# A change to a kernel

A Trainium2 kernel in Tile. Each change is traced through the code before it is run; then its result is given, and at the end why.

## The inputs

The reference program's inputs, by name, type and shape:

~~~text
x: float32 [2, 1024, 256]
cond_2048: float32 [2, 512]
cond_1024: float32 [2, 256]
mask_BxS_ik0: int32 [2, 1024]
mask_BxS_ff1: float32 [2, 1024]
L0_cond_ln_g: float32 [256]
L0_cond_ln_b: float32 [256]
L0_cond_ada_w: float32 [768, 512]
L0_cond_ada_b: float32 [768]
L0_cond_in_proj_w: float32 [1024, 256]
L0_cond_conv_w: float32 [512, 4]
L0_cond_conv_b: float32 [512]
L0_cond_x_proj_w: float32 [96, 512]
L0_cond_dt_proj_w: float32 [512, 64]
L0_cond_dt_proj_b: float32 [512]
L0_cond_A_log: float32 [512, 16]
L0_cond_D_param: float32 [512]
L0_cond_out_proj_w: float32 [256, 512]
L1_cond_norm1_g: float32 [256]
L1_cond_norm1_b: float32 [256]
L1_cond_norm2_g: float32 [256]
L1_cond_norm2_b: float32 [256]
L1_cond_Wx: float32 [512, 256]
L1_cond_bx: float32 [512]
L1_cond_Wz: float32 [512, 256]
L1_cond_bz: float32 [512]
L1_cond_Wf: float32 [256, 512]
L1_cond_bf: float32 [256]
L1_cond_Wada: float32 [768, 512]
L1_cond_bada: float32 [768]
L1_cond_Wc1: float32 [512, 512]
L1_cond_bc1: float32 [512]
L1_cond_Wc2: float32 [512, 512]
L1_cond_bc2: float32 [512]
L1_cond_Wdbc1: float32 [96, 512]
L1_cond_Wdt1: float32 [512, 64]
L1_cond_bdt1: float32 [512]
L1_cond_Alog1: float32 [512, 16]
L1_cond_Dp1: float32 [512]
L1_cond_Wdbc2: float32 [96, 512]
L1_cond_Wdt2: float32 [512, 64]
L1_cond_bdt2: float32 [512]
L1_cond_Alog2: float32 [512, 16]
L1_cond_Dp2: float32 [512]
L2_cond_norm_scale: float32 [256]
L2_cond_norm_bias: float32 [256]
L2_cond_Wq: float32 [256, 256]
L2_cond_bq: float32 [256]
L2_cond_Wk: float32 [256, 256]
L2_cond_bk: float32 [256]
L2_cond_Wv: float32 [256, 256]
L2_cond_bv: float32 [256]
L2_cond_film_emb_W: float32 [512, 512]
L2_cond_film_emb_b: float32 [512]
L2_cond_film_norm_scale: float32 [256]
L2_cond_film_norm_bias: float32 [256]
L2_cond_film_out_W: float32 [256, 256]
L2_cond_film_out_b: float32 [256]
L3_cond_norm_w: float32 [256]
L3_cond_norm_b: float32 [256]
L3_cond_q_w: float32 [256, 256]
L3_cond_q_b: float32 [256]
L3_cond_k_w: float32 [256, 256]
L3_cond_k_b: float32 [256]
L3_cond_v_w: float32 [256, 256]
L3_cond_v_b: float32 [256]
L3_cond_emb_w: float32 [512, 512]
L3_cond_emb_b: float32 [512]
L3_cond_sb_norm_w: float32 [256]
L3_cond_sb_norm_b: float32 [256]
L3_cond_out_w: float32 [256, 256]
L3_cond_out_b: float32 [256]
~~~

## The kernel

This version passes the check below. Parts that the changes do not touch are left out, as marked.

~~~python
from contextlib import ExitStack
import concourse.bass as bass
import concourse.tile as tile
from concourse import mybir
from concourse._compat import with_exitstack
from concourse.bass import ts
from concourse.bass_utils import run_bass_kernel_spmd
from concourse.masks import make_identity
F32 = mybir.dt.float32
I32 = mybir.dt.int32
AF = mybir.ActivationFunctionType
ALU = mybir.AluOpType
AX = mybir.AxisListType
B, T, D, DI, N, R = 2, 1024, 256, 512, 16, 64
H, DH = 16, 16
P = 128
NT = T // P
NS, DS = 4, 32
# ... lines 19 to 24 stand in the diff
    ("ln_g0", 2), ("ln_b0", 2), ("ada_b0", 4), ("conv_w", 16), ("conv_b", 4),
    ("dt_b0", 4), ("D0", 4), ("Alog0", 64),
    ("n2g", 2), ("n2b", 2), ("bx", 4), ("bz", 4), ("bc1", 4), ("bc2", 4),
    ("dt_b1", 4), ("dt_b2", 4), ("D1", 4), ("D2", 4), ("Alog1", 64), ("Alog2", 64),
    ("ng2", 2), ("nb2", 2), ("bk2", 2), ("emb_b2", 4), ("fg2", 2), ("fb2", 2),
    ("ng3", 2), ("nb3", 2), ("bq3", 4), ("bk3", 4), ("emb_b3", 4), ("fg3", 2), ("fb3", 2),
    ("mask3", 16),
):
    _COLS[_name] = (_NCOLS, _n)
    _NCOLS += _n
_ROWS = {n: i for i, n in enumerate(("bf1", "bq2", "bv2", "bo2", "bv3", "bo3"))}
@with_exitstack
def kernel_body(ctx: ExitStack, tc: tile.TileContext, a: dict, out: bass.AP):
    nc = tc.nc
# ... lines 39 to 45 stand in the diff
    home = [act]
    def abuf(shape=(P, T), dtype=F32):
        return home[0].tile(list(shape), dtype, tag="act", name="act_t")
    wides = []
    def wide(tag="wide"):
        bufs = {"dA": 2, "ys": 1, "wide": 3}[tag]
        return wides[-1].tile([P, T], F32, tag=tag, name=f"{tag}_t", bufs=bufs)
    def bank():
        return psC.tile([P, 512], F32, tag="bank", name="bank_t")
    def hb():
# ... lines 56 to 61 stand in the diff
    nc.sync.dma_start(cT, a["condT"])
    mcol_i = const.tile([P, B * NT], I32, tag="mcol_i", name="mcol_i")
    nc.sync.dma_start(mcol_i, a["mask_i_cols"])
    ident = const.tile([P, P], F32, tag="ident", name="ident")
    make_identity(nc, ident)
    ones = const.tile([1, P], F32, tag="ones", name="ones")
    nc.gpsimd.memset(ones, 1.0)
    eps = const.tile([P, 1], F32, tag="eps", name="eps")
    nc.gpsimd.memset(eps, EPS)
    one = const.tile([P, 1], F32, tag="one", name="one")
    nc.gpsimd.memset(one, 1.0)
# ... lines 73 to 86 left out
    fold = const.tile([P, DS], F32, tag="fold", name="fold")
    nc.vector.tensor_reduce(fold, ident.rearrange("p (c n) -> p c n", n=NS), AX.X, ALU.add)
    keep = const.tile([P, B * NT], F32, tag="keep", name="keep")
    nc.vector.tensor_scalar(keep, mcol_i, 1.0, None, ALU.not_equal)
    def col(name, i=0, n=1):
        at, size = _COLS[name]
        assert i + n <= size
        return cols[:, at + i : at + i + n]
    def row(name):
        t = small.tile([1, D], F32, tag="row", name="row", bufs=1)
# ... lines 97 to 99 left out
    for i in range(3):
        t = const.tile([P, 64], F32, tag=f"negA{i}", name=f"negA{i}")
        nc.scalar.activation(t, col(f"Alog{i}", 0, 64), AF.Exp)
        nc.vector.tensor_scalar_mul(t, t, -1.0)
        negA.append(t)
    sc = const.tile([P, 4, B], F32, tag="sc", name="sc")
    nc.scalar.activation(sc, cT, AF.Silu)
    def small_t(shape, tag, bufs=2):
        return small.tile(list(shape), F32, tag=tag, name=tag, bufs=bufs)
    def load_k(name, width):
# ... lines 110 to 116 stand in the diff
        o = const.tile([P, n, B], F32, tag=f"cc_{bias}", name=f"cc_{bias}")
# ... lines 118 to 124 stand in the diff
        nc.vector.tensor_tensor(
            o, ps[:, : n * B].rearrange("p (c b) -> p c b", b=B),
            col(bias, 0, n).unsqueeze(2).to_broadcast([P, n, B]), ALU.add,
        )
        return o
    def cond_rows(w, scb, brow, at, b, name):
# ... lines 131 to 140 stand in the diff
        s = const.tile([P, 2, B], F32, tag=f"{name}s", name=f"{name}s")
        o = const.tile([P, 2, B], F32, tag=f"{name}o", name=f"{name}o")
        for c in range(2):
            nc.vector.tensor_scalar(
                s[:, c, :], mod[:, scale_at + c, :], 1.0, None, ALU.add
            )
            nc.vector.scalar_tensor_tensor(
                o[:, c, :], s[:, c, :], col(bias, c), mod[:, shift_at + c, :], ALU.mult, ALU.add
            )
            nc.vector.tensor_scalar(s[:, c, :], s[:, c, :], col(g, c), None, ALU.mult)
        return s, o
    def spread_cond():
        scb = abuf((P, 4, B, P))
        nc.vector.tensor_copy(scb, sc.unsqueeze(3).to_broadcast([P, 4, B, P]))
# ... lines 155 to 166 stand in the diff
        nc.sync.dma_start(brow, a["ada_row1"])
        w = load_k("ada_w1", 3 * D)
        g1 = abuf((P, 2, D))
        nc.sync.dma_start(g1[:, 0, :], a["norm1_g"].partition_broadcast(P))
        nc.sync.dma_start(g1[:, 1, :], a["norm1_b"].partition_broadcast(P))
        yield
        for b in range(B):
            o = cond_rows(w, scb, brow, 0, b, f"shift1_{b}")
            yield
            s = cond_rows(w, scb, brow, D, b, f"scale1_{b}")
            yield
            cond["gate1"].append(cond_rows(w, scb, brow, 2 * D, b, f"gate1_{b}"))
            t = small_t((P, D), "t")
            nc.gpsimd.tensor_scalar(s, s, 1.0, None, ALU.add)
            nc.gpsimd.tensor_tensor(t, s, g1[:, 1, :], ALU.mult)
            nc.gpsimd.tensor_tensor(o, o, t, ALU.add)
            nc.gpsimd.tensor_tensor(s, s, g1[:, 0, :], ALU.mult)
            cond["s1"].append(s)
            cond["o1"].append(o)
            yield
        for i in (2, 3):
            w = load_k(f"emb_w{i}", 2 * D)
            cond[f"aff{i}"] = affine(
                cond_cols(w, f"emb_b{i}", 4), 0, 2, f"fg{i}", f"fb{i}", f"aff{i}"
            )
            yield
    def weight(name, k, width):
        t = wp.tile([P, k, width], F32, tag=f"w{k * width}", name=f"w_{name}")
        nc.sync.dma_start(t, a[name].rearrange("(k p) m -> p k m", p=P))
        return t
    def weight64(name):
        t = wp.tile([R, DI], F32, tag="dt", name=f"w_{name}")
        nc.sync.dma_start(t, a[name])
        return t
    def positions(src, i):
        return src[ts(i, 512), :].rearrange("(t p) d -> p t d", p=P)
    def pipe(*pairs):
        last = None
        for make, use in pairs:
            if last is not None:
                last[0](last[1])
            last = (use, make())
            yield
        last[0](last[1])
        yield
    def stats(src):
        mv = small_t((P, 4, 2), "mv", 4)
        for j in range(4):
            st = small_t((P, 6), "st", 4)
            nc.vector.bn_stats(st, src[:, j, :])
            nc.vector.bn_aggr(mv[:, j, :], st)
        return mv
    def root(mv):
        r = small_t((P, 4), "rstd", 4)
        nc.scalar.activation(r, mv[:, :, 1], AF.Ln, bias=eps)
        nc.scalar.activation(r, r, AF.Exp, scale=-0.5)
        return r
    def refine(mv, r):
        q = small_t((P, 4), "newt", 4)
        nc.vector.scalar_tensor_tensor(q, mv[:, :, 1], EPS, r, ALU.add, ALU.mult)
        nc.vector.tensor_tensor(q, q, r, ALU.mult)
        nc.vector.tensor_scalar(q, q, -0.5, 1.5, ALU.mult, ALU.add)
        nc.vector.tensor_tensor(r, r, q, ALU.mult)
        nc.vector.scalar_tensor_tensor(q, mv[:, :, 0], -1.0, r, ALU.mult, ALU.mult)
        return q
    def scaled(src, r, q):
        o = abuf((P, 4, D))
        for j in range(4):
            nc.scalar.activation(
                o[:, j, :], src[:, j, :], AF.Identity,
                bias=q[:, j : j + 1], scale=r[:, j : j + 1],
            )
        return o
    def normed(src, res):
        mvs = []
        for t in src:
            mvs.append(stats(t))
            yield
        rs = [root(mv) for mv in mvs]
        yield
        qs = [refine(mv, r) for mv, r in zip(mvs, rs)]
        yield
        for t, r, q in zip(src, rs, qs):
            res.append(scaled(t, r, q))
            yield
    def channels(src, dst, func, scale, bias):
# ... lines 253 to 259 stand in the diff
                dst[c][:, ts(i, 512)], ps, func, bias=bias(c), scale=scale(c)
            )
        return pipe(*(
            (lambda i=i, c=c: turn(i, c), lambda ps, i=i, c=c: take(i, c, ps))
            for i in range(2) for c in range(2)
        ))
    def project(w, wat, src, m, ch):
# ... lines 267 to 304 stand in the diff
    def heads4(w, src):
        pair = [wide() for _ in range(2)]
        for j in range(4):
            r = slice(32 * j, 32 * j + 32)
            nc.tensor.matmul(
                pair[j // 2][:, ts(j % 2, 512)], w(r), src(r), start=True, stop=True
            )
        return pair
    def diag(v, name):
        t = small_t((P, P), name, 1 if name != "dgD" else 2)
        nc.gpsimd.tensor_scalar(t, ident, v, None, ALU.mult)
        return t
    def ssm_inputs(key, u, w_xp, w_dt, dt_b, st):
        dbl = abuf((R + 2 * N, T))
# ... lines 319 to 325 stand in the diff
            return ps
        def take(ch, ps):
            nc.scalar.copy(dbl[:, ts(ch, 512)], ps[: R + 2 * N, :])
        yield from pipe(*(
            (lambda ch=ch: low(ch), lambda ps, ch=ch: take(ch, ps)) for ch in range(2)
        ))
# ... lines 332 to 361 stand in the diff
            nc.sync.dma_start(xt[i], positions(a["x"][b], i))
        w_in = weight("in_w", 2, 2 * DI)
        yield
        o = []
        yield from normed(xt, o)
        xn = [abuf() for _ in range(2)]
        s0, o0 = cond["aff0"]
        yield from channels(
            o, xn, AF.Identity, lambda c: s0[:, c, b : b + 1], lambda c: o0[:, c, b : b + 1]
        )
        w_xp, w_dt = weight("xp_w0", 4, R + 2 * N), weight64("dt_w0")
        u = []
        st["u"] = dbuf((DI, T), f"u0{b}")
# ... lines 375 to 406 stand in the diff
        def one_way(i, st):
            wz = weight(f"c{i}_w", 4, DI)
            w_xp, w_dt = weight(f"xp_w{i}", 4, R + 2 * N), weight64(f"dt_w{i}")
            st["u"] = dbuf((DI, T), f"u{i}{b}")
            z = []
            yield from projected(
                wz, 0, mz, AF.Identity, lambda m: col(f"bc{i}", m), z, True, st["u"]
            )
            yield from ssm_inputs(f"{i}{b}", z, w_xp, w_dt, f"dt_b{i}", st)
        def first():
            xt = [abuf((P, 4, D)) for _ in range(2)]
            for i in range(2):
# ... lines 419 to 425 stand in the diff
                nc.vector.tensor_tensor(v, v, twice(cond["s1"][b], 4), ALU.mult)
                nc.gpsimd.tensor_tensor(v, v, twice(cond["o1"][b], 4), ALU.add)
                yield
            o = []
            yield from normed(skip, o)
            for i, v in enumerate(skip):
                nc.gpsimd.tensor_tensor(v, v, twice(cond["gate1"][b], 4), ALU.mult)
                nc.gpsimd.tensor_tensor(xt[i], xt[i], v, ALU.add)
                nc.sync.dma_start(positions(st1["x"], i), xt[i])
                yield
            xn.extend(abuf() for _ in range(2))
            yield from channels(
                o, xn, AF.Identity, lambda c: col("n2g", c), lambda c: col("n2b", c)
            )
            yield from projected(
                w_xz, DI, xn, AF.Identity, lambda m: col("bz", m), mz
# ... lines 442 to 448 stand in the diff
    def residual(y, w, bias, gate, src, dst):
        def part(v, t2):
            return v[ts(t2, 2 * P), :].rearrange("(t p) d -> p t d", p=P)
        def make(t2):
            xr = small_t((P, 2, D), "xr")
            nc.sync.dma_start(xr, part(src, t2))
            return xr, by_position(w, y, t2, bias)
        def use(t2, v):
            xr, ps = v
            t = small_t((P, 2, D), "t2")
            nc.vector.tensor_tensor(t, ps, twice(gate), ALU.mult)
            nc.gpsimd.tensor_tensor(xr, xr, t, ALU.add)
            nc.sync.dma_start(part(dst, t2), xr)
        return pipe(*(
            (lambda t2=t2: make(t2), lambda v, t2=t2: use(t2, v)) for t2 in range(NT // 2)
        ))
# ... lines 465 to 486 stand in the diff
        def load_bc(self, k):
            for w in range(2):
                t = bcp.tile([P, T], F32, tag="bc", name="bc")
                at = w * N + k * NS
                nc.sync.dma_start(
                    t,
# ... lines 493 to 560 stand in the diff
                nc.vector.tensor_tensor(t, self.ys[d], self.rest[d]["g"], ALU.mult)
                self.res.append(t)
            else:
                if d == 0:
# ... lines 565 to 620 stand in the diff
        for _ in steps:
            pass
    def stylize(b, xb, y, aff, w_o, bias, last):
        s, o = cond[aff]
        hT = [abuf() for _ in range(2)]
        yn = []
        run(normed(y, yn))
        run(channels(
            yn, hT, AF.Silu, lambda c: s[:, c, b : b + 1], lambda c: o[:, c, b : b + 1]
        ))
        for t2 in range(NT // 2):
            ps = by_position(w_o, hT, t2, bias)
            xs = xb[t2 // 2][:, ts(t2 % 2, 2), :]
            nc.vector.tensor_tensor(xs, xs, ps, ALU.add)
# ... lines 635 to 638 left out
    def normed_channels(xb, g, bias):
        xn = [abuf() for _ in range(2)]
        o = []
        run(normed(xb, o))
        run(channels(o, xn, AF.Identity, lambda c: col(g, c), lambda c: col(bias, c)))
        return xn
    def layer2(b, xb, w2):
        xn = normed_channels(xb, "ng2", "nb2")
        mneg_i = abuf((P, T), I32)
        nc.sync.dma_start(mneg_i, a["mask_i"][b].partition_broadcast(P))
        mneg = abuf()
        nc.vector.tensor_scalar(mneg, mneg_i, 1.0, NEG, ALU.is_equal, ALU.mult)
        kp = [abuf((P, 4, D)) for _ in range(2)]
        for c in range(2):
            kT = abuf()
            for ch in range(2):
                nc.vector.scalar_tensor_tensor(
                    kT[:, ts(ch, 512)], project(w2, D, xn, c, ch), col("bk2", c),
                    mneg[:, ts(ch, 512)], ALU.add, ALU.add,
# ... lines 658 to 661 left out
            nc.scalar.activation(kT, kT, AF.Exp, bias=mx, accum_out=sm)
            nc.vector.reciprocal(sm, sm)
            nc.vector.tensor_scalar(kT, kT, sm, None, ALU.mult)
            for i in range(2):
                ps = bank()
                for j in range(4):
                    nc.tensor.transpose(ps[:, ts(j, P)], kT[:, ts(4 * i + j, P)], ident)
                nc.scalar.copy(
# ... lines 670 to 672 left out
        vp = [abuf((P, 4, D)) for _ in range(2)]
        for t2 in range(NT // 2):
            ps = by_position(w2[:, :, 2 * D : 3 * D], xn, t2, r_bv2)
            for i in range(2):
                t = 2 * t2 + i
                nc.vector.tensor_scalar(
                    vp[t // 4][:, t % 4, :], ps[:, i, :],
                    keep[:, b * NT + t : b * NT + t + 1], None, ALU.mult,
                )
        r_bq2 = row("bq2")
        qT = [abuf() for _ in range(2)]
        rq = small.tile([P, NT, H], F32, tag="rq", name="rq")
        for t2 in range(NT // 2):
            ps = by_position(w2[:, :, 0:D], xn, t2, r_bq2)
# ... lines 687 to 691 left out
            nc.vector.tensor_tensor(
                qv, pv, mx.unsqueeze(2).to_broadcast([P, 2 * H, DH]), ALU.subtract
            )
            nc.scalar.activation(q, q, AF.Exp)
            rv = rq[:, ts(t2, 2), :].rearrange("p t h -> p (t h)")
            nc.vector.tensor_reduce(rv, qv, AX.X, ALU.add)
            nc.vector.reciprocal(rv, rv)
            ps = bank()
            for c in range(2):
                for i in range(2):
                    nc.tensor.transpose(ps[:, ts(2 * c + i, P)], q[:, i, ts(c, P)], ident)
            for c in range(2):
                nc.scalar.copy(qT[c][:, ts(t2, 256)], ps[:, ts(c, 256)])
        at = small.tile([P, 2, P], F32, tag="at", name="at")
# ... lines 706 to 730 left out
    def layer3(b, xb, w_qk, w_vo):
        xn = normed_channels(xb, "ng3", "nb3")
# ... lines 733 to 737 left out
        for t2 in range(NT // 2):
# ... lines 739 to 742 left out
            for i in range(2):
                nc.vector.tensor_scalar(
                    v[:, i, :, 0:DH], ps[:, i, :].rearrange("p (h e) -> p h e", e=DH),
                    col("mask3", b * NT + 2 * t2 + i), None, ALU.mult,
                )
            va.append(v)
        ya = []
        for g in range(4):
            qa, ka = abuf(), abuf()
            for ch in range(2):
                nc.scalar.activation(
                    qa[:, ts(ch, 512)], project(w_qk, 0, xn, g, ch), AF.Identity,
                    bias=col("bq3", g),
                )
                ps = bank()
                for k in range(2):
                    nc.tensor.matmul(
                        ps, w_qk[:, k, 512 + g * P : 512 + (g + 1) * P], xn[k][:, ts(ch, 512)],
# ... lines 761 to 763 left out
                nc.scalar.activation(
                    ka[:, ts(ch, 512)], ps, AF.Identity, bias=col("bk3", g)
                )
            mx = abuf((P, NT, P))
# ... lines 768 to 781 left out
            for ch in range(2):
                ps = bank()
                for t in range(4):
                    nc.tensor.transpose(ps[:, ts(t, P)], mx[:, 4 * ch + t, :], ident)
# ... lines 786 to 788 left out
            def scores(step):
                ch, t = divmod(step, NT)
                return heads4(lambda r: ka[r, ts(t, P)], lambda r: qa[r, ts(ch, 512)])
            yg = abuf()
            ahead = scores(0)
            for step in range(2 * NT):
                ch, t = divmod(step, NT)
                if t == 0:
                    av = bank()
                es = [hb() for _ in range(2)]
                for e, ps in zip(es, ahead):
                    nc.scalar.activation(e, ps, AF.Exp)
                if step + 1 < 2 * NT:
                    ahead = scores(step + 1)
                for j in range(4):
                    nc.tensor.matmul(
                        av[32 * j : 32 * j + 32, :],
                        va[t // 2][:, t % 2, 4 * g + j, :], es[j // 2][:, ts(j % 2, 512)],
# ... lines 807 to 810 left out
            ya.append(yg)
        y = [abuf((P, 4, D)) for _ in range(2)]
        for t in range(NT):
            ps = bank()
            for g in range(4):
                nc.tensor.transpose(ps[:, ts(g, P)], ya[g][:, ts(t, P)], ident)
# ... lines 817 to 819 left out
            nc.vector.tensor_tensor(
                y[t // 4][:, t % 4, :].rearrange("p (h e) -> p h e", e=DH),
                pv[:, :, 0:DH], rs.to_broadcast([P, H, DH]), ALU.mult,
            )
        stylize(b, xb, y, "aff3", w_vo[:, :, D:], row("bo3"), True)
    x0 = [dbuf((T, D), f"x0{b}") for b in range(B)]
    x2 = [dbuf((T, D), f"x2{b}") for b in range(B)]
    with ExitStack() as s:
# ... lines 828 to 834 stand in the diff
        s01 = Scan("01", negA[0], "D0", False, True)
        s10 = Scan("10", negA[1], "D1", False, False)
        s20 = Scan("20", negA[2], "D2", True, True, s10)
        s11 = Scan("11", negA[1], "D1", False, False)
        s21 = Scan("21", negA[2], "D2", True, True, s11)
        p00, p01 = layer0(0, s00.st), layer0(1, s01.st)
        p10, p20 = layer1(0, x0[0], s10.st, s20.st)
        p11, p21 = layer1(1, x0[1], s11.st, s21.st)
        later = cond_later()
        def out0(b, y):
            yield from residual(
                y, weight("out_w0", 4, D), None, cond["gate0"][b], a["x"][b], x0[b]
            )
        def out1(b, x1, y):
            yield from residual(
# ... lines 850 to 869 stand in the diff
            behind.step()
    home[0] = ctx.enter_context(tc.tile_pool(name="act2", bufs=20))
    wides.append(ctx.enter_context(tc.tile_pool(name="psA", bufs=3, space=bass.MemoryType.PSUM)))
    w2 = weight("w2", 2, 4 * D)
    xb = []
    for b in range(B):
        xb.append([abuf((P, 4, D)) for _ in range(2)])
# ... lines 877 to 879 left out
    w_qk = weight("qk_w3", 2, 2 * DI)
    w_vo = weight("vo_w3", 2, 2 * D)
    for b in range(B):
        layer3(b, xb[b], w_qk, w_vo)
def _layout(i):
    import numpy as np
    f = {k: np.asarray(v) for k, v in i.items()}
    def cols(v):
        return v.reshape(-1, P).T
    def cols2(v):
        return v.reshape(-1, P, v.shape[1]).transpose(1, 0, 2).reshape(P, -1)
    def states(v):
        o = v.reshape(DI // DS, DS, NK, NS).transpose(1, 3, 0, 2)
        return o.reshape(P, -1)
    def heads(v, const_at=None):
        o = np.zeros((*v.shape[:-1], H, 32), v.dtype)
        o[..., :DH] = v.reshape(*v.shape[:-1], H, DH)
        if const_at is not None:
            o[..., const_at] = 1.0
        return o.reshape(*v.shape[:-1], H * 32)
    by_name = {
        "ln_g0": cols(f["L0_cond_ln_g"]), "ln_b0": cols(f["L0_cond_ln_b"]),
        "ada_b0": cols(f["L0_cond_ada_b"][: 2 * D]),
        "conv_w": cols2(f["L0_cond_conv_w"]), "conv_b": cols(f["L0_cond_conv_b"]),
# ... lines 904 to 906 left out
        "bx": cols(f["L1_cond_bx"]), "bz": cols(f["L1_cond_bz"]),
# ... lines 908 to 924 left out
    arrays = {
        "x": f["x"],
        "condT": f["cond_2048"].T.reshape(4, P, B).transpose(1, 0, 2),
# ... lines 928 to 932 left out
        "ada_w0": f["L0_cond_ada_w"].T, "ada_row0": f["L0_cond_ada_b"][None, :],
        "ada_w1": f["L1_cond_Wada"].T, "ada_row1": f["L1_cond_bada"][None, :],
        "norm1_g": f["L1_cond_norm1_g"], "norm1_b": f["L1_cond_norm1_b"],
        "emb_w2": f["L2_cond_film_emb_W"], "emb_w3": f["L3_cond_emb_w"],
        "in_w": f["L0_cond_in_proj_w"].T, "xp_w0": f["L0_cond_x_proj_w"].T,
        "dt_w0": f["L0_cond_dt_proj_w"].T, "out_w0": f["L0_cond_out_proj_w"].T,
        "xz_w": np.concatenate([f["L1_cond_Wx"].T, f["L1_cond_Wz"].T], axis=1),
        "c1_w": f["L1_cond_Wc1"].T, "c2_w": f["L1_cond_Wc2"].T,
        "xp_w1": f["L1_cond_Wdbc1"].T, "dt_w1": f["L1_cond_Wdt1"].T,
        "xp_w2": f["L1_cond_Wdbc2"].T, "dt_w2": f["L1_cond_Wdt2"].T,
        "f_w": f["L1_cond_Wf"].T,
# ... lines 944 to 963 left out
~~~

## The check

Each version is built for the chip and then run in the instruction-level simulator with its race detector on. The run must end, and the outputs must be finite and agree with the reference within bounds. A version can fail by a data race, a semaphore race, a deadlock, NaN or inf, wrong values, a read of memory that it has not written, or a refusal by the build. The simulator fills memory that was never written with NaN and refuses most reads of bytes that still belong to an earlier tile. Tile gives a tile its slot at its first write; tiles of one tag take their slots in the order in which the code first writes them, while other ready work may be reordered; a deadlock over slots is found when the kernel is built.

## Change 1, to the kernel above

~~~diff
--- before.py
+++ after.py
@@ -19,6 +19,7 @@
 NK = N // NS
 EPS = 1e-5
 NEG = -1e30
+RATES = (800, 800, 800, 800, 800, 800)
 _COLS = {}
 _NCOLS = 0
 for _name, _n in (
@@ -39,7 +40,7 @@
     const = ctx.enter_context(tc.tile_pool(name="const", bufs=1))
     wp = ctx.enter_context(tc.tile_pool(name="wp", bufs=1))
     act = ctx.enter_context(tc.tile_pool(name="act", bufs=13))
-    hbp = ctx.enter_context(tc.tile_pool(name="hbp", bufs=5))
+    hbp = ctx.enter_context(tc.tile_pool(name="hbp", bufs=6))
     small = ctx.enter_context(tc.tile_pool(name="small", bufs=2))
     dram = ctx.enter_context(tc.tile_pool(name="dram", bufs=1, space=bass.MemoryType.DRAM))
     psC = ctx.enter_context(tc.tile_pool(name="psC", bufs=2, space=bass.MemoryType.PSUM))
@@ -56,6 +57,13 @@
         return hbp.tile([P, T], F32, tag="hb", name="hb_t")
     def dbuf(shape, name):
         return dram.tile(list(shape), F32, tag=name, name=name)
+    work = [0]
+    def mm(o, w, x, **kw):
+        work[0] += x.shape[-1]
+        nc.tensor.matmul(o, w, x, **kw)
+    def flip(o, x):
+        work[0] += P // 2
+        nc.tensor.transpose(o, x, ident)
     cols = const.tile([P, _NCOLS], F32, tag="cols", name="cols")
     nc.sync.dma_start(cols, a["cols"])
     cT = const.tile([P, 4, B], F32, tag="cT", name="cT")
@@ -110,7 +118,7 @@
         tiles = []
         for k in range(4):
             t = abuf((P, width))
-            nc.sync.dma_start(t, a[name][ts(k, P), :])
+            nc.sync.dma_start(t, a[name][ts(k, P), :width])
             tiles.append(t)
         return tiles
     def cond_cols(w, bias, n):
@@ -118,7 +126,7 @@
         ps = bank()
         for c in range(n):
             for k in range(4):
-                nc.tensor.matmul(
+                mm(
                     ps[:, c * B : (c + 1) * B], w[k][:, ts(c, P)], sc[:, k, :],
                     start=(k == 0), stop=(k == 3),
                 )
@@ -131,10 +139,8 @@
         o = const.tile([P, D], F32, tag=name, name=name)
         ps = bank()
         for k in range(4):
-            nc.tensor.matmul(
-                ps[:, :D], scb[:, k, b, :], w[k][:, at : at + D], start=(k == 0), stop=False
-            )
-        nc.tensor.matmul(ps[:, :D], ones, brow[:, at : at + D], start=False, stop=True)
+            mm(ps[:, :D], scb[:, k, b, :], w[k][:, at : at + D], start=(k == 0), stop=False)
+        mm(ps[:, :D], ones, brow[:, at : at + D], start=False, stop=True)
         nc.scalar.copy(o, ps[:, :D])
         return o
     def affine(mod, scale_at, shift_at, g, bias, name):
@@ -155,12 +161,23 @@
         return scb
     cond = {"gate1": [], "s1": [], "o1": []}
     def cond_first():
-        w = load_k("ada_w0", 3 * D)
+        w = load_k("ada_w0", 2 * D)
         cond["aff0"] = affine(cond_cols(w, "ada_b0", 4), 2, 0, "ln_g0", "ln_b0", "aff0")
-        scb = spread_cond()
-        brow = abuf((1, 3 * D))
-        nc.sync.dma_start(brow, a["ada_row0"])
-        cond["gate0"] = [cond_rows(w, scb, brow, 2 * D, b, f"gate0_{b}") for b in range(B)]
+        def gates():
+            scb = spread_cond()
+            brow, w = abuf((1, D)), abuf((P, 4, D))
+            nc.sync.dma_start(brow, a["ada_row0"][:, 2 * D :])
+            nc.sync.dma_start(
+                w, a["ada_w0"][:, 2 * D :].rearrange("(k p) m -> p k m", p=P)
+            )
+            yield
+            cond["gate0"] = []
+            for b in range(B):
+                cond["gate0"].append(
+                    cond_rows([w[:, k, :] for k in range(4)], scb, brow, 0, b, f"gate0_{b}")
+                )
+                yield
+        return gates()
     def cond_later():
         scb = spread_cond()
         brow = abuf((1, 3 * D))
@@ -253,7 +270,7 @@
         def turn(i, c):
             ps = bank()
             for j in range(4):
-                nc.tensor.transpose(ps[:, ts(j, P)], src[i][:, j, ts(c, P)], ident)
+                flip(ps[:, ts(j, P)], src[i][:, j, ts(c, P)])
             return ps
         def take(i, c, ps):
             nc.scalar.activation(
@@ -267,38 +284,53 @@
         ps = bank()
         n = len(src)
         for k in range(n):
-            nc.tensor.matmul(
+            mm(
                 ps, w[:, k, wat + m * P : wat + (m + 1) * P], src[k][:, ts(ch, 512)],
                 start=(k == 0), stop=(k == n - 1),
             )
         return ps
-    def projected(w, wat, src, func, bias, res, keep=True, to=None):
+    def silu(t):
+        nc.scalar.activation(t, t, AF.Silu)
+        nc.scalar.preload_act_table_set("natural_log_exp_and_others")
+    def projected(w, wat, src, func, bias, res, keep=True, to=None, count=None):
         def take(m, ch, ps):
             if ch == 0:
                 res.append(abuf())
             kw = {} if bias is None else {"bias": bias(m)}
-            nc.scalar.activation(res[-1][:, ts(ch, 512)], ps, func, **kw)
-            if ch == 1:
-                if to is not None:
-                    nc.sync.dma_start(to[ts(m, P), :], res[-1])
-                if not keep:
-                    res.pop()
-        return pipe(*(
-            (lambda m=m, ch=ch: project(w, wat, src, m, ch),
-             lambda ps, m=m, ch=ch: take(m, ch, ps))
-            for m in range(4) for ch in range(2)
-        ))
+            nc.scalar.activation(res[-1][:, ts(ch, 512)], ps, AF.Identity, **kw)
+        def leave(m):
+            if func is AF.Silu:
+                silu(res[-1])
+            if to is not None:
+                nc.sync.dma_start(to[ts(m, P), :], res[-1])
+            if not keep:
+                res.pop()
+            if count is not None:
+                count.append(m)
+        ps = project(w, wat, src, 0, 0)
+        yield
+        for m in range(4):
+            take(m, 0, ps)
+            ps = project(w, wat, src, m, 1)
+            yield
+            take(m, 1, ps)
+            if m < 3:
+                ps = project(w, wat, src, m + 1, 0)
+            if func is AF.Silu:
+                yield
+            leave(m)
+            yield
     def by_position(w, src, t2, bias=None):
         ps = bank().rearrange("p (t d) -> p t d", t=2)
         n = len(src)
         for i in range(2):
             for k in range(n):
-                nc.tensor.matmul(
+                mm(
                     ps[:, i, :], src[k][:, ts(2 * t2 + i, P)], w[:, k, :],
                     start=(k == 0), stop=(bias is None and k == n - 1),
                 )
             if bias is not None:
-                nc.tensor.matmul(ps[:, i, :], ones, bias, start=False, stop=True)
+                mm(ps[:, i, :], ones, bias, start=False, stop=True)
         return ps
     def twice(v, n=2):
         return v.unsqueeze(1).to_broadcast([P, n, D])
@@ -319,7 +351,7 @@
         def low(ch):
             ps = bank()
             for k in range(4):
-                nc.tensor.matmul(
+                mm(
                     ps[: R + 2 * N, :], w_xp[:, k, :], u[k][:, ts(ch, 512)],
                     start=(k == 0), stop=(k == 3),
                 )
@@ -332,30 +364,32 @@
         st["bc"] = dbuf((2 * N, T), f"bc_{key}")
         nc.sync.dma_start(st["bc"], dbl[R : R + 2 * N, :])
         st["dt"] = dbuf((2, DI, T), f"dt_{key}")
-        made = []
         def high(d, ch):
             ps = bank()
-            nc.tensor.matmul(
-                ps, w_dt[:, ts(d, P)], dbl[:R, ts(ch, 512)], start=True, stop=True
-            )
+            mm(ps, w_dt[:, ts(d, P)], dbl[:R, ts(ch, 512)], start=True, stop=True)
             return ps
-        def parts(d, ch, ps):
-            if ch == 0:
-                made.append((abuf(), abuf()))
-            dt, dtu = made[-1]
+        def parts(d, ch, ps, dt, dtu):
             nc.scalar.activation(dt[:, ts(ch, 512)], ps, AF.Abs, bias=col(dt_b, d))
             nc.scalar.activation(dtu[:, ts(ch, 512)], ps, AF.Relu, bias=col(dt_b, d))
-            if ch == 1:
-                nc.scalar.activation(dt, dt, AF.Exp, scale=-1.0)
-                nc.scalar.activation(dt, dt, AF.Ln, bias=one)
-                nc.gpsimd.tensor_tensor(dt, dt, dtu, ALU.add)
-                nc.sync.dma_start(st["dt"][0, ts(d, P), :], dt)
-                nc.gpsimd.tensor_tensor(dtu, dt, u[d], ALU.mult)
-                nc.sync.dma_start(st["dt"][1, ts(d, P), :], dtu)
-        yield from pipe(*(
-            (lambda d=d, ch=ch: high(d, ch), lambda ps, d=d, ch=ch: parts(d, ch, ps))
-            for d in range(4) for ch in range(2)
-        ))
+        ps = high(0, 0)
+        yield
+        for d in range(4):
+            dt, dtu = abuf(), abuf()
+            parts(d, 0, ps, dt, dtu)
+            ps = high(d, 1)
+            yield
+            parts(d, 1, ps, dt, dtu)
+            yield
+            nc.scalar.activation(dt, dt, AF.Exp, scale=-1.0)
+            nc.scalar.activation(dt, dt, AF.Ln, bias=one)
+            if d < 3:
+                ps = high(d + 1, 0)
+            yield
+            nc.gpsimd.tensor_tensor(dt, dt, dtu, ALU.add)
+            nc.sync.dma_start(st["dt"][0, ts(d, P), :], dt)
+            nc.gpsimd.tensor_tensor(dtu, dt, u[d], ALU.mult)
+            nc.sync.dma_start(st["dt"][1, ts(d, P), :], dtu)
+            st["have"].append(d)
     def layer0(b, st):
         xt = [abuf((P, 4, D)) for _ in range(2)]
         for i in range(2):
@@ -375,32 +409,31 @@
         st["g"] = dbuf((DI, T), f"g0{b}")
         for m in range(4):
             dg = [diag(col("conv_w", 4 * m + j), f"dg{j}") for j in range(4)]
-            xin = abuf()
-            def take(ch, ps):
-                nc.scalar.copy(xin[:, ts(ch, 512)], ps)
-            yield from pipe(*(
-                (lambda ch=ch: project(w_in, 0, xn, m, ch), lambda ps, ch=ch: take(ch, ps))
-                for ch in range(2)
-            ))
+            xin, t = abuf(), abuf()
             def conv(ch):
                 ps = bank()
                 for j in range(4):
                     lag = j if ch == 0 else 0
-                    nc.tensor.matmul(
+                    mm(
                         ps[:, lag:], dg[3 - j], xin[:, 512 * ch + lag - j : 512 * ch + 512 - j],
                         start=(j == 0), stop=(j == 3),
                     )
                 return ps
-            t = abuf()
-            def silu(ch, ps):
-                nc.scalar.activation(t[:, ts(ch, 512)], ps, AF.Silu, bias=col("conv_b", m))
-            yield from pipe(*(
-                (lambda ch=ch: conv(ch), lambda ps, ch=ch: silu(ch, ps)) for ch in range(2)
-            ))
+            def shifted(ch, ps):
+                nc.scalar.activation(t[:, ts(ch, 512)], ps, AF.Identity, bias=col("conv_b", m))
+            yield from pipe(
+                (lambda: project(w_in, 0, xn, m, 0), lambda ps: nc.scalar.copy(xin[:, :512], ps)),
+                (lambda: project(w_in, 0, xn, m, 1), lambda ps: nc.scalar.copy(xin[:, 512:], ps)),
+                (lambda: conv(0), lambda ps: shifted(0, ps)),
+                (lambda: conv(1), lambda ps: shifted(1, ps)),
+            )
+            silu(t)
             nc.sync.dma_start(st["u"][ts(m, P), :], t)
             u.append(t)
-        yield from projected(w_in, DI, xn, AF.Silu, None, [], False, st["g"])
         yield from ssm_inputs(f"0{b}", u, w_xp, w_dt, "dt_b0", st)
+        yield from projected(
+            w_in, DI, xn, AF.Silu, None, [], False, st["g"], st["gates"]
+        )
     def layer1(b, x0, st1, st2):
         mz = []
         xn = []
@@ -419,7 +452,7 @@
                 nc.sync.dma_start(xt[i], positions(x0, i))
             w_xz = weight("xz_w", 2, 2 * DI)
             st1["x"] = dbuf((T, D), f"x1{b}")
-            yield
+            yield 2 * T
             skip = []
             yield from normed(xt, skip)
             for v in skip:
@@ -442,7 +475,7 @@
             )
             st2["g"] = dbuf((DI, T), f"g1{b}")
             yield from projected(
-                w_xz, 0, xn, AF.Silu, lambda m: col("bx", m), [], False, st2["g"]
+                w_xz, 0, xn, AF.Silu, lambda m: col("bx", m), [], False, st2["g"], st2["gates"]
             )
             yield from one_way(1, st1)
         return first(), one_way(2, st2)
@@ -465,22 +498,32 @@
     class Behind:
         def __init__(self):
             self.queue = []
+            self.credit = 0
         def add(self, *steps):
             self.queue.extend(steps)
+        def first(self, steps):
+            self.queue.insert(0, steps)
         def step(self):
             while self.queue:
+                at = work[0]
                 try:
-                    next(self.queue[0])
-                    return
+                    least = next(self.queue[0])
+                    return max(work[0] - at, least or 256)
                 except StopIteration:
                     self.queue.pop(0)
-        def finish(self, steps):
-            while any(steps is q for q in self.queue):
+            return 0
+        def slot(self, columns):
+            self.credit = min(self.credit + columns, 2 * T)
+            while self.queue and self.credit > 0:
+                self.credit -= self.step()
+        def until(self, done):
+            while not done():
+                assert self.queue
                 self.step()
     behind = Behind()
     class Scan:
         def __init__(self, key, nA, Dp, rev, gate, add=None):
-            self.st = {"key": key}
+            self.st = {"key": key, "have": [], "gates": []}
             self.nA, self.Dp, self.rev, self.gate, self.add = nA, Dp, rev, gate, add
             self.bc = [[None] * NK, [None] * NK]
             self.sp, self.ys, self.rest, self.res = {}, {}, {}, []
@@ -493,68 +536,71 @@
                     self.st["bc"][at : at + NS, :].unsqueeze(0).to_broadcast([DS, NS, T]),
                 )
                 self.bc[w][k] = t
-        def load_spread(self, c):
-            self.sp[c] = []
-            for w in range(2):
-                t = spread.tile([P, T], F32, tag=f"sp{w}", name=f"sp{w}")
-                nc.sync.dma_start(
-                    t,
-                    self.st["dt"][w, c * DS : (c + 1) * DS, :]
-                    .unsqueeze(1).to_broadcast([DS, NS, T]),
-                )
-                self.sp[c].append(t)
+        def load_spread(self, c, w):
+            behind.until(lambda: len(self.st["have"]) > c // 4)
+            t = spread.tile([P, T], F32, tag=f"sp{w}", name=f"sp{w}")
+            nc.sync.dma_start(
+                t,
+                self.st["dt"][w, c * DS : (c + 1) * DS, :]
+                .unsqueeze(1).to_broadcast([DS, NS, T]),
+            )
+            self.sp[c, w] = t
         def load_rest(self, d):
             srcs = {"u": self.st["u"]}
             if self.add is not None:
                 srcs["y"] = self.add.st["y"]
-            if self.gate:
-                srcs["g"] = self.st["g"]
             self.rest[d] = {"D": diag(col(self.Dp, d), "dgD")}
             for key, src in srcs.items():
-                t = fin.tile(
-                    [P, T], F32, tag=f"f{key}", name=f"f{key}", bufs=2 if key == "g" else 1
-                )
+                t = fin.tile([P, T], F32, tag=f"f{key}", name=f"f{key}")
                 nc.sync.dma_start(t, src[ts(d, P), :])
                 self.rest[d][key] = t
+        def load_gate(self, d):
+            if self.gate:
+                behind.until(lambda: len(self.st["gates"]) > d)
+                t = fin.tile([P, T], F32, tag="fg", name="fg")
+                nc.sync.dma_start(t, self.st["g"][ts(d, P), :])
+                self.rest[d]["g"] = t
         def decay(self, c, k):
             dA = wide("dA")
             at = c * NK + k
-            nc.scalar.activation(dA, self.sp[c][0], AF.Exp, scale=self.nA[:, at : at + 1])
+            nc.scalar.activation(dA, self.sp[c, 0], AF.Exp, scale=self.nA[:, at : at + 1])
             return dA
         def inputs(self, c, k):
             e = hb()
-            nc.gpsimd.tensor_tensor(e, self.sp[c][1], self.bc[0][k], ALU.mult)
+            nc.gpsimd.tensor_tensor(e, self.sp[c, 1], self.bc[0][k], ALU.mult)
             return e
         def tile(self, c, k, dA, e):
-            h = e if k == NK - 1 else dA
+            far = k % 2 == 1 and c % 2 == 0
+            h = e if far else dA
             if self.rev:
                 nc.vector.tensor_tensor_scan(
                     h[:, ::-1], dA[:, ::-1], e[:, ::-1], 0.0, ALU.mult, ALU.add
                 )
             else:
                 nc.vector.tensor_tensor_scan(h, dA, e, 0.0, ALU.mult, ALU.add)
-            eng = nc.gpsimd if k == NK - 1 else nc.vector
+            eng = nc.gpsimd if far else nc.vector
             eng.tensor_tensor(e, h, self.bc[1][k], ALU.mult)
-        def fold(self, c, k, e):
-            d, at = divmod(c, 4)
-            if at == 0 and k == 0:
-                self.ys[d] = wide("ys")
-                rest = self.rest[d]
-                for ch in range(2):
-                    nc.tensor.matmul(
-                        self.ys[d][:, ts(ch, 512)], rest["D"], rest["u"][:, ts(ch, 512)],
-                        start=True, stop=False,
-                    )
-                    if self.add is not None:
-                        nc.tensor.matmul(
-                            self.ys[d][:, ts(ch, 512)], ident, rest["y"][:, ts(ch, 512)],
-                            start=False, stop=False,
-                        )
+        def begin(self, d):
+            self.ys[d] = wide("ys")
+            rest = self.rest[d]
             for ch in range(2):
                 nc.tensor.matmul(
-                    self.ys[d][at * DS : (at + 1) * DS, ts(ch, 512)], fold,
-                    e[:, ts(ch, 512)], start=False, stop=(k == NK - 1),
-                )
+                    self.ys[d][:, ts(ch, 512)], rest["D"], rest["u"][:, ts(ch, 512)],
+                    start=True, stop=False,
+                )
+                if self.add is not None:
+                    nc.tensor.matmul(
+                        self.ys[d][:, ts(ch, 512)], ident, rest["y"][:, ts(ch, 512)],
+                        start=False, stop=False,
+                    )
+        def fold(self, d, cp, k, es):
+            for ch in range(2):
+                for j, e in enumerate(es):
+                    at = (2 * cp + j) * DS
+                    nc.tensor.matmul(
+                        self.ys[d][at : at + DS, ts(ch, 512)], fold, e[:, ts(ch, 512)],
+                        start=False, stop=(k == NK - 1),
+                    )
         def finish(self, d):
             t = yp.tile([P, T], F32, tag="y", name="y")
             if self.gate:
@@ -565,56 +611,79 @@
                     self.st["y"] = dbuf((DI, T), f"y_{self.st['key']}")
                 nc.scalar.copy(t, self.ys[d])
                 nc.sync.dma_start(self.st["y"][ts(d, P), :], t)
-    def chain(scans, ready, rates, after):
-        tiles = [(i, c, k) for i in range(len(scans)) for c in range(DI // DS) for k in range(NK)]
-        dA, e = {}, {}
-        owed = 0.0
-        loaded = set()
-        def load(i, c):
-            if i < len(scans) and c <= last_c and (i, c) not in loaded:
-                loaded.add((i, c))
-                scans[i].load_spread(c)
-        def ahead(n, made, kind):
-            if n < len(tiles) and n not in made:
-                i, c, k = tiles[n]
-                made[n] = getattr(scans[i], kind)(c, k)
-        last_c = DI // DS - 1
-        behind.finish(ready[0])
-        for k in range(NK):
-            scans[0].load_bc(k)
-        load(0, 0)
-        scans[0].load_rest(0)
-        for n, (i, c, k) in enumerate(tiles):
+    def chain(scans, rates, after):
+        pairs = [
+            (i, d, cp, k)
+            for i in range(len(scans)) for d in range(4) for cp in range(2) for k in range(NK)
+        ]
+        made = {"decay": {}, "inputs": {}}
+        def ahead(n, kind):
+            if n < 2 * len(pairs):
+                i, d, cp, k = pairs[n // 2]
+                made[kind][n] = getattr(scans[i], kind)(4 * d + 2 * cp + n % 2, k)
+        def fold(p):
+            i, d, cp, k = pairs[p]
+            if cp == 0 and k == 0:
+                scans[i].begin(d)
+            scans[i].fold(d, cp, k, [made["inputs"].pop(2 * p + j) for j in range(2)])
+        def following(p):
+            q = p - pairs[p][3] + NK
+            if q < len(pairs):
+                i, d, cp, _ = pairs[q]
+                return scans[i], 4 * d + 2 * cp
+        s = scans[0]
+        behind.until(lambda: s.st["have"])
+        for w in range(2):
+            s.load_spread(0, w)
+        s.load_bc(0)
+        for w in range(2):
+            s.load_spread(1, w)
+        for k in range(1, NK):
+            s.load_bc(k)
+        s.load_rest(0)
+        ahead(0, "decay")
+        ahead(0, "inputs")
+        ahead(1, "inputs")
+        for p, (i, d, cp, k) in enumerate(pairs):
             s = scans[i]
-            if k == 0:
-                if c == last_c - 1 and i + 1 < len(scans):
-                    behind.finish(ready[i + 1])
-                    scans[i + 1].load_rest(0)
-                elif c % 4 == 2 and c < last_c - 1:
-                    s.load_rest(c // 4 + 1)
-                if c == last_c and i + 1 < len(scans):
-                    scans[i + 1].load_bc(0)
-                    load(i + 1, 0)
-                else:
-                    load(i, c + 1)
-            for m in range(n, n + 2):
-                ahead(m, dA, "decay")
-            for m in range(n, n + 3):
-                ahead(m, e, "inputs")
-            owed += rates[i]
-            while owed >= 1.0:
-                behind.step()
-                owed -= 1.0
-            if k == 1 and c % 4 == 0:
-                if c:
-                    s.finish(c // 4 - 1)
-                elif i:
-                    scans[i - 1].finish(3)
+            nxt = following(p)
+            final = d == 3 and cp == 1
+            if k == 0 and nxt:
+                for w in range(2):
+                    nxt[0].load_spread(nxt[1], w)
+            if k == 1 and cp == 1:
+                if d < 3:
+                    s.load_rest(d + 1)
+                elif nxt:
+                    nxt[0].load_rest(0)
+            ahead(2 * p + 2, "inputs")
+            if k == 2 and nxt:
+                nxt[0].load_spread(nxt[1] + 1, 1)
+            ahead(2 * p + 1, "decay")
+            if p:
+                fold(p - 1)
+            first = cp == 0 and k == 0
+            ended = first and p and ((i, d - 1) if d else (i - 1, 3))
+            if ended and not scans[ended[0]].gate:
+                scans[ended[0]].finish(ended[1])
+            behind.slot(rates[i])
+            s.tile(4 * d + 2 * cp, k, made["decay"].pop(2 * p), made["inputs"][2 * p])
+            if ended:
+                if scans[ended[0]].gate:
+                    scans[ended[0]].finish(ended[1])
+                if d == 0:
                     after[i - 1]()
-            s.tile(c, k, dA.pop(n), e[n])
-            s.fold(c, k, e.pop(n))
-            if c == last_c and k < NK - 1 and i + 1 < len(scans):
-                scans[i + 1].load_bc(k + 1)
+            if first:
+                s.load_gate(d)
+            ahead(2 * p + 2, "decay")
+            if k == 2 and nxt:
+                nxt[0].load_spread(nxt[1] + 1, 0)
+            ahead(2 * p + 3, "inputs")
+            behind.slot(rates[i])
+            s.tile(4 * d + 2 * cp + 1, k, made["decay"].pop(2 * p + 1), made["inputs"][2 * p + 1])
+            if final and i + 1 < len(scans):
+                scans[i + 1].load_bc(k)
+        fold(len(pairs) - 1)
         scans[-1].finish(3)
         after[-1]()
     def run(steps):
@@ -828,7 +897,7 @@
         s.enter_context(tc.manual_schedule())
         bcp, spread, fin, yp = [
             s.enter_context(tc.tile_pool(name=n, bufs=k))
-            for n, k in (("bcp", 10), ("spread", 2), ("fin", 1), ("yp", 4))
+            for n, k in (("bcp", 8), ("spread", 3), ("fin", 1), ("yp", 4))
         ]
         wides.append(s.enter_context(tc.tile_pool(name="psS", bufs=1, space=bass.MemoryType.PSUM)))
         s00 = Scan("00", negA[0], "D0", False, True)
@@ -850,20 +919,19 @@
                 y, weight("f_w", 4, D), row("bf1"), cond["gate1"][b], x1, x2[b]
             )
         behind.add(p00)
-        behind.step()
-        cond_first()
-        behind.add(p01, later)
+        for _ in range(7):
+            behind.step()
+        behind.add(cond_first(), p01, later, p10, p20, p11, p21)
         chain(
             [s00, s01, s10, s20, s11, s21],
-            [p00, later, p10, p20, p11, p21],
-            [1.1, 1.2, 1.2, 1.2, 1.2, 1.0],
+            RATES,
             [
-                lambda: behind.add(out0(0, s00.res), p10),
-                lambda: behind.add(out0(1, s01.res), p20, p11),
+                lambda: behind.first(out0(0, s00.res)),
+                lambda: behind.first(out0(1, s01.res)),
                 lambda: None,
-                lambda: behind.add(out1(0, s10.st["x"], s20.res), p21),
+                lambda: behind.first(out1(0, s10.st["x"], s20.res)),
                 lambda: None,
-                lambda: behind.add(out1(1, s11.st["x"], s21.res)),
+                lambda: behind.first(out1(1, s11.st["x"], s21.res)),
             ],
         )
         while behind.queue:
~~~

### Trace

1. Hunks in order.
   - `RATES` is added, six times 800. `hbp` goes from 5 to 6.
   - `mm` and `flip` wrap matmul and transpose and count columns in `work[0]`. `load_k` slices `:width`.
   - `cond_first` loads only 2*D columns and returns a generator `gates()` with act tiles scb, brow and w.
   - `channels`, `project`, `by_position` and `low` use the wrappers.
   - `silu(t)` is SBUF in-place Silu plus a table preload. `projected` is unrolled, with a `count` list.
   - `ssm_inputs` is unrolled and appends to `st["have"]`. `layer0` runs the gate projection last. `layer1` yields 2*T and counts gates.
   - `Behind` gets credit, `first` and `until`. `Scan` keys spread by (c, w), loads gates separately (tag fg, one buffer), and splits `begin` from `fold`.
   - `chain` works on pairs of chunks. Pools: bcp 10 to 8, spread 2 to 3. The startup takes 7 steps, and the out generators go to the queue's head.

2. Space. [P, T] F32 is 4096 bytes. hbp +4096, bcp -8192, spread with two tags +8192, fg from 2 to 1 -4096: the sum is 0. PSUM: dA 2x2, ys 2, psC 2, which is 8 banks, unchanged.

3. Startup: is `cond["aff0"]` there when p00 reads it? p00's yields are one after `w_in`, two for stats, one root, one refine, two scaled: 7. `for _ in range(7)` stops exactly there, and `s0, o0 = cond["aff0"]` comes in step 8, after `cond_first()` has run as an argument. Act tiles then are xt 2, o 2, w 4, at most 8 of 13. `cond_cols` reads `ts(c, P)` for c < 4, 512 columns, all loaded.

4. `gates()`: w is [P, 4, D] from columns 2D on, and `cond_rows` gets slices with at=0. brow is [1, D] and is read at 0:256. All bytes are written by the two DMAs. The generator follows p00 and holds 3 act tiles.

5. Act tiles in layer0: xn now stays live through `ssm_inputs`. xn 2, u 4, dbl 1, dt and dtu 2 make 9; in the conv loop xn 2, u up to 3, xin and t make 7. In one_way: mz 4, z 4, dbl 1, dt and dtu 2, so 11. The next pair is written after the last readers of the old one are issued. The limit is 13.

6. `pipe` in layer0: each use comes before the next make, so `xin[:, 512:]` is copied before `conv(0)` is built, and `conv(1)` reads 509:1021 and the like, all written. `shifted` fills both halves of t before `silu(t)`. In `projected`, take(m,0), project(m,1), take(m,1), then leave(m): both halves are written before Silu and the DMA, and `res.pop()` comes after.

7. psC has 2 banks and generators may now be interleaved by `first`. A suspended projection holds one unread bank. out0 holds another, and its `use` comes before its next `make`, so the freed slot serves. When the suspended one resumes, `take` precedes `project`. At most 2 live. Weights: out_w0 and f_w have tag w1024; the suspended ones use w2048, w384 and dt. Small tags xr, t2 and row are not used by a suspended layer. No cycle.

8. hb slots. Before the loop inputs 0 and 1. In pair p, `ahead(2p+2)` gives 2p-2 to 2p+2, 5 live; `fold(p-1)` issues the readers of two; `ahead(2p+3)` leaves 4. The pool has 6. dA: 2p and 2p+1, then tile pops 2p before 2p+2 is made: 2 of 2. Each wait refers to a reader issued earlier.

9. Spread, 3 buffers per tag. Group (0,1) at k=0 loads c=2: three live. At k=2, sp1 of c=3 needs the slot of c=0, whose last reader inputs(0,3) is `ahead(2p+2, "inputs")` just above. sp0 of c=3 needs decay(0,3), issued by `ahead(2p+2, "decay")` just above. Next k=0 loads c=4 and needs c=1: inputs(1,3) was issued at k=2, decay(1,3) at k=3. Last group: nxt is the next scan or None, which is guarded. Data: `until(len(have) > c // 4)` returns only after both dt DMAs of that d are traced.

10. bcp 8 buffers: is an old bc tile overwritten? In the final group at k, `load_bc(k)` for the next scan follows both tiles of that k, and inputs(14,k) and inputs(15,k) came earlier. Two slots are free each time. The next scan's inputs(0,0) is asked for at k=3, with bc 0 loaded at k=0; inputs(0,1) comes a pair later. Closed.

11. ys and fin. At a `first` pair fold(p-1) runs, then `finish(d-1)`, and `begin(d)` only in the next pair: one ys buffer suffices. `load_gate(d)` follows the gated finish that read the old fg. `load_rest(d+1)` at cp=1, k=1 follows `begin(d)`'s reads of fu and fy. s20 reads s10's y row 0 after s10.finish(0) created it. Inside `Scan.fold` the name `fold` resolves to the const tile, as chain's function is local. `begin` starts every column on all 128 partitions, so the quadrant matmuls without start accumulate correctly.

12. far is k odd and c even: h is e in SBUF, and GpSimd reads e and bc only, so no PSUM operand reaches it, which the Trainium skill's PSUM page forbids. Otherwise the product is on VectorE.

13. yp has 4 buffers, all held by a gated scan's res: are the out matmuls issued before the next scan's finish(0)? From `after` to an ungated finish(0) there are 15 slots, 12000 columns. The largest relevant debt is 2560. out1 takes 2560 per step, so its fourth make starts once 7680 is spent; 12000 - 2560 = 9440 exceeds that. out0 takes 2048 per step and has more room. Gated s01 has 16 slots. No deadlock over yp.

14. Does a layer1 load read x0 before out0 writes it? s00 gives 64 x 800 = 51200. The remaining p00 needs about 12500, gates 2560, p01 over 41000, later 7680: p10 cannot start before out0(0) is put in front. Two scans give about 102400, while p00's rest, gates, p01, out0, later and p10 already exceed that, so out0(1) is in front by then. gate0 is filled before out0 runs, since forced p01 progress implies `gates()` is exhausted.

15. Preload: `silu` calls `preload_act_table_set` with a set the Trainium skill's ScalarE page names as holding exp and ln. It touches no tile. Whether the builder accepts it in this place is not shown by the printed lines. A missing table is normally loaded before the activation that needs it, by that page, so values do not depend on it.

16. Forecast. The riskiest accesses are the yp slots against the credit scheme and the spread slot of c=0 reused at k=2; the first is closed by the 12000 against 7680 columns, the second by `ahead(2 * p + 2, "decay")` standing before `load_spread(nxt[1] + 1, 0)`. No fault was found, so a pass is expected, with residual risk in the preload call.

Verdict before the run: it passes the check (chance of passing: 83 in 100).

### Result

The version passed the check.

## Why change 1 passed

A near version deadlocked:

~~~text
DeadlockException: Deadlock detected!
Tile fg_1802 (needed by I-1803, InstDMACopy from kernel.py::554) is waiting for a slot of tag 'fg' (without tag= or offset=, a tile's tag is its name) of pool 'fin' (bufs=1); all of that tag's slots are held by fg_1546.
Tile y_1800 (needed by I-1801, InstTensorTensor from kernel.py::600) is waiting for a slot of tag 'y' (without tag= or offset=, a tile's tag is its name) of pool 'yp' (bufs=4); all of that tag's slots are held by y_1065, y_1279, y_1544, y_844.
Tile dA_t_1847 (needed by I-1848, InstActivation from kernel.py::559) is waiting for a slot of tag 'dA' of pool 'psS' (bufs=2); all of that tag's slots are held by dA_t_1779, dA_t_1804.
[cut]
~~~

From that version to this one (the hunks that bear on the fault; 2 others are left out):

~~~diff
--- before.py
+++ after.py
@@ -497,4 +502,6 @@
         def add(self, *steps):
             self.queue.extend(steps)
+        def first(self, steps):
+            self.queue.insert(0, steps)
         def step(self):
             while self.queue:
@@ -915,15 +922,15 @@
         for _ in range(7):
             behind.step()
-        behind.add(cond_first(), p01, later)
+        behind.add(cond_first(), p01, later, p10, p20, p11, p21)
         chain(
             [s00, s01, s10, s20, s11, s21],
             RATES,
             [
-                lambda: behind.add(out0(0, s00.res), p10),
-                lambda: behind.add(out0(1, s01.res), p20, p11),
+                lambda: behind.first(out0(0, s00.res)),
+                lambda: behind.first(out0(1, s01.res)),
                 lambda: None,
-                lambda: behind.add(out1(0, s10.st["x"], s20.res), p21),
+                lambda: behind.first(out1(0, s10.st["x"], s20.res)),
                 lambda: None,
-                lambda: behind.add(out1(1, s11.st["x"], s21.res)),
+                lambda: behind.first(out1(1, s11.st["x"], s21.res)),
             ],
         )
~~~

The place most easily broken is tag `y`. `yp` has four buffers, a gated scan keeps all four in `res`, and `by_position` reads every `src[k]` on each call. So the slots free only after the fourth `make` of `residual` is traced, and that must come before the next scan's `finish(0)`.

The near version used `behind.add(out0(0, s00.res), p10)`, behind whatever remained of `p01` and `later`. Its message fits: `y_1800`, an InstTensorTensor as in a gated `finish`, waits on `y_844`, `y_1065`, `y_1279` and `y_1544`. These are likely `s00.res` against `s01.finish(0)`. `fg_1802` then waits for `fg_1546`, whose reader is that same finish.

Here `self.queue.insert(0, steps)` puts the output generator first. Three steps cost 6144 columns in out0 and 7680 in out1, against 15 slots of 800, 12000, or 16 slots, 12800, before gated `s01`. `load_gate` may run it sooner through `until`.

Queueing `p10` from the start is safe because `p01` and `later` still stand ahead when `out0(0)` is inserted; `p11` lies behind `p10` and `p20` in the queue. The deciding rule, that a slot frees only after its readers, which here, under `tc.manual_schedule()`, must be traced before the tile that waits, comes from the code and the message.

The trace in hindsight. The forecast was right. Step 13 decided it: it named the `yp` slots, the 15 slots giving 12000 columns, and 7680 for three out1 steps, and these recount. The near run confirms that this was the real risk.

Step 14 reaches the right order but counts only credit; steps forced by `until` are not charged. The conclusion survives for `p10`, since forcing for `s01` before `out0(0)` is inserted stops at the first entry of `have`, with the rest of `p01` and all of `later` still ahead of `p10`.

Step 15 left the builder's acceptance of the table preload open; the pass settles that for the build. Its effect on a chip was not run.

To carry over. When deferred work is the last reader of a full tile pool, count the work queued ahead of it plus its own steps up to the last read, against the credit granted before the next tile of that tag is written; inserting at the head or the tail of the queue decides it.
